# Attention score stack re-laid into two head classes on separate row ranges, with the row-maximum matmuls split over two PE row tiles and issued in pairs

A Trainium2 kernel in raw Bass, reviewed for correctness before it was run.

## The reference

~~~python
import numpy as np
import jax
import jax.numpy as jnp
def _softmax(x, axis=-1):
    return jax.nn.softmax(x, axis=axis)
def _gelu(x):
    return jax.nn.gelu(x, approximate=True)
def _silu(x):
    return jax.nn.silu(x)
def _sigmoid(x):
    return jax.nn.sigmoid(x)
def _layernorm(x, axis=-1, eps=1e-05):
    m = jnp.mean(x, axis=axis, keepdims=True)
    v = jnp.var(x, axis=axis, keepdims=True)
    return (x - m) / jnp.sqrt(v + eps)
def _scatter_add(tgt, idx, src, axis=0):
    return tgt.at[idx].add(src)
def _segment_sum(src, seg, n):
    return jax.ops.segment_sum(src, seg, n)
kernel_name = 'mk_prb_d1_jaxref_r8_150ec5'
def setup_inputs(seed: int=0):
    np.random.seed(seed)
    _w = jnp.asarray
    def _L0_attn_setup():
        import jax, jax.numpy as jnp
        import numpy as np
        B, S, D, H = (2, 128, 128, 16)
        DK = D // H
        DE = D // 8
        SCALE = 1.0 / float(np.sqrt(DK))
        def _reference_tuple_inner(X, Wq, Wk, Wv, Wo, We):
            b, s, d = X.shape
            h, dk = (H, d // H)
            ctx = X @ We.T
            influence = jnp.einsum('bqe,bke->bqk', ctx, ctx)
            def heads(W):
                return (X @ W.T).reshape(b, s, h, dk).transpose(0, 2, 1, 3)
            Q, K, V = (heads(Wq), heads(Wk), heads(Wv))
            scores = jnp.einsum('bhqd,bhkd->bhqk', Q, K) * SCALE + 0.1 * influence[:, None]
            attn = jax.nn.softmax(scores, axis=-1)
            out = jnp.einsum('bhqk,bhkd->bhqd', attn, V)
            out = out.transpose(0, 2, 1, 3).reshape(b, s, d) @ Wo.T
            return (out, attn)
        key = jax.random.key(seed)
        ks = jax.random.split(key, 6)
        p = lambda k, shape: jax.random.normal(k, shape, dtype=jnp.float32) * 0.02
        return {'X': jax.random.normal(ks[0], (B, S, D), dtype=jnp.float32), 'Wq': p(ks[1], (D, D)), 'Wk': p(ks[2], (D, D)), 'Wv': p(ks[3], (D, D)), 'Wo': p(ks[4], (D, D)), 'We': p(ks[5], (DE, D))}
    _L0_attn_in = _L0_attn_setup()
    def _L0_ffn_setup():
        import jax, jax.numpy as jnp
        import numpy as np
        NUM_EXPERTS = 8
        TOP_K = 2
        key = jax.random.key(seed)
        ks = jax.random.split(key, 6)
        B, S, D, F = (2, 256, 128, 512)
        E = NUM_EXPERTS
        sd = 1.0 / np.sqrt(D)
        sf = 1.0 / np.sqrt(F)
        return {'x': jax.random.normal(ks[0], (B, S, D), dtype=jnp.float32), 'gate_w': jax.random.normal(ks[1], (E, D), dtype=jnp.float32) * sd, 'w1': jax.random.uniform(ks[2], (F, E, D), dtype=jnp.float32, minval=-sd, maxval=sd), 'b1': jax.random.uniform(ks[3], (E, F), dtype=jnp.float32, minval=-sd, maxval=sd), 'w2': jax.random.uniform(ks[4], (D, E, F), dtype=jnp.float32, minval=-sf, maxval=sf), 'b2': jax.random.uniform(ks[5], (E, D), dtype=jnp.float32, minval=-sf, maxval=sf)}
    _L0_ffn_in = _L0_ffn_setup()
    _d = {'L0_attn_X': _L0_attn_in['X'], 'L0_attn_Wq': _L0_attn_in['Wq'], 'L0_attn_Wk': _L0_attn_in['Wk'], 'L0_attn_Wv': _L0_attn_in['Wv'], 'L0_attn_Wo': _L0_attn_in['Wo'], 'L0_attn_We': _L0_attn_in['We'], 'L0_ffn_gate_w': _L0_ffn_in['gate_w'], 'L0_ffn_w1': _L0_ffn_in['w1'], 'L0_ffn_b1': _L0_ffn_in['b1'], 'L0_ffn_w2': _L0_ffn_in['w2'], 'L0_ffn_b2': _L0_ffn_in['b2']}
    _x0 = _d['L0_attn_X']
    _d['L0_attn_X'] = jax.random.normal(jax.random.fold_in(jax.random.key(seed), 1), (32, 256, 128), dtype=_x0.dtype)
    del _x0
    return _d
def reference(L0_attn_X, L0_attn_Wq, L0_attn_Wk, L0_attn_Wv, L0_attn_Wo, L0_attn_We, L0_ffn_gate_w, L0_ffn_w1, L0_ffn_b1, L0_ffn_w2, L0_ffn_b2):
    def _L0_attn_ref(X, Wq, Wk, Wv, Wo, We):
        import jax, jax.numpy as jnp
        import numpy as np
        B, S, D, H = (2, 128, 128, 16)
        DK = D // H
        DE = D // 8
        SCALE = 1.0 / float(np.sqrt(DK))
        def _reference_tuple_inner(X, Wq, Wk, Wv, Wo, We):
            b, s, d = X.shape
            h, dk = (H, d // H)
            ctx = X @ We.T
            influence = jnp.einsum('bqe,bke->bqk', ctx, ctx)
            def heads(W):
                return (X @ W.T).reshape(b, s, h, dk).transpose(0, 2, 1, 3)
            Q, K, V = (heads(Wq), heads(Wk), heads(Wv))
            scores = jnp.einsum('bhqd,bhkd->bhqk', Q, K) * SCALE + 0.1 * influence[:, None]
            attn = jax.nn.softmax(scores, axis=-1)
            out = jnp.einsum('bhqk,bhkd->bhqd', attn, V)
            out = out.transpose(0, 2, 1, 3).reshape(b, s, d) @ Wo.T
            return (out, attn)
        return _reference_tuple_inner(X, Wq, Wk, Wv, Wo, We)[0]
    def _L0_ffn_ref(x, gate_w, w1, b1, w2, b2):
        import jax, jax.numpy as jnp
        import numpy as np
        NUM_EXPERTS = 8
        TOP_K = 2
        logits = jnp.einsum('bsd,ed->bse', x, gate_w)
        probs = jax.nn.softmax(logits, axis=-1)
        topk_probs, topk_idx = jax.lax.top_k(probs, TOP_K)
        oh = jax.nn.one_hot(topk_idx, NUM_EXPERTS, dtype=x.dtype)
        h = jnp.einsum('bsd,fed,bske->bskf', x, w1, oh)
        h = h + jnp.take(b1, topk_idx, axis=0)
        h = jax.nn.gelu(h)
        y = jnp.einsum('bskf,def,bske->bskd', h, w2, oh)
        y = y + jnp.take(b2, topk_idx, axis=0)
        out = jnp.sum(y * topk_probs[..., None], axis=-2)
        return out
    x = L0_attn_X
    xn = _layernorm(x, axis=-1)
    x = x + _L0_attn_ref(xn, L0_attn_Wq, L0_attn_Wk, L0_attn_Wv, L0_attn_Wo, L0_attn_We) + _L0_ffn_ref(xn, L0_ffn_gate_w, L0_ffn_w1, L0_ffn_b1, L0_ffn_w2, L0_ffn_b2)
    return x
_drawn_inputs = setup_inputs
def setup_inputs(seed=0):
    import zlib
    import numpy as np
    out = dict(_drawn_inputs(seed))
    spreads = {}
    factors = {'L0_attn_Wq': 8.0,
     'L0_attn_Wk': 8.0,
     'L0_attn_Wv': 8.0,
     'L0_attn_Wo': 8.0,
     'L0_attn_We': 8.0,
     'L0_ffn_b1': 6.983,
     'L0_ffn_b2': 4.924}
    for name, (base, spread) in spreads.items():
        noise = np.random.default_rng([zlib.crc32(name.encode()), seed]).standard_normal(out[name].shape)
        drawn = base * np.exp(spread * noise) if base else spread * noise
        out[name] = jnp.asarray(drawn.astype(out[name].dtype))
    for name, factor in factors.items():
        out[name] = (out[name] * factor).astype(out[name].dtype)
    return out
~~~

## The kernel before

This version passed the check below.

Parts that the change does not touch are left out, as marked.

~~~python
from contextlib import ExitStack
import concourse.bass as bass
from concourse import mybir
F32 = mybir.dt.float32
F16 = mybir.dt.float16
I32 = mybir.dt.int32
U32 = mybir.dt.uint32
ALU = mybir.AluOpType
ACT = mybir.ActivationFunctionType
AX = mybir.AxisListType
P = 128
D = 128
B = 32
S = 256
H = 16
DK = D // H
DE = D // 8
NE = 8
FF = 512
FC = FF // P
NT = B * S // P
EPS = 1e-5
SLOT = 256
ET = -(-(2 * B * S) // SLOT) + NE
NA = 8
VB = 272
DIGIT = 3
ROWS = 3 * DK + 3 * DE
WCH = 1024
WS = 2.0 ** 8
FS = 2.0 ** 10
SCALE = DK ** -0.5
CTX = (0.1 / SCALE) ** 0.5
RW = 2 * D + 2
LAG = 2
ZROWS = 9
RANGES = ((0, 16), (16, 32), (32, 64))
START = 4
HALF = B // 2
NW = 3 * D + 32
CQ, CK, CV, CE, CG = 0, D, 2 * D, 3 * D, 3 * D + DE
TERMS = ((0, 0), (0, 1), (1, 0))
# ... lines 43 to 53 left out
ALL = dict.fromkeys("plmxoc", True)
def attention_steps(eng, b0, body):
# ... lines 56 to 60 left out
    for k in range(b0 + HALF - 4, b0 + HALF + 2):
        body(Step(k // 2, k % 2), attention_flags(k, b0), k)
def expert_steps(body, expert_of=lambda t: None, first=-1, last=ET, e=None):
    for t in range(first, last + 1):
        e, e_before = (expert_of(t) if 0 <= t < ET else None), e
# ... lines 66 to 76 left out
def build(nc, X, Wsmall, Wo, W12, B1, B2, out):
    with ExitStack() as ctx:
        def sb(name, shape, dt):
            return ctx.enter_context(nc.sbuf_tensor(name, shape, dt))
        def sem(name):
            return ctx.enter_context(nc.semaphore(name))
        slots_x = nc.dram_tensor("slots_x", [ET * SLOT, RW // 2], F32, kind="Internal").ap()
        slots_y = nc.dram_tensor("slots_y", [ET * SLOT, D], F32, kind="Internal").ap()
        qk_dram = nc.dram_tensor("qk_dram", [2, 3 * DK, H * 2 * S], F16, kind="Internal").ap()
        ctx_dram = nc.dram_tensor("ctx_dram", [2, B // 2, 2 * DE, 6 * S], F16, kind="Internal").ap()
        x = sb("x", [P, NT, D], F32)
        rows = sb("rows", [P, NT, RW], F16)
        xT = sb("xT", [P, 2, B * S], F16)
        w12 = sb("w12", [P, 2, 2 * NE * FF], F16)
        w_stage = sb("w_stage", [P, WCH], F32)
        w1, w2 = w12[:, :, 0:NE * FF], w12[:, :, NE * FF:2 * NE * FF]
        ws = sb("ws", [P, 2, NW], F16)
        wo = sb("wo", [P, D], F32)
        b1 = sb("b1", [P, NE * FC], F32)
        stack = sb("stack", [P, 2, H, 2, S], F16)
        A = sb("A", [P, NA, 2, S], F32)
        V = sb("V", [P, 2, 4 * VB], F32)
        O = sb("O", [P, 2, 2, S], F32)
# ... lines 100 to 163 left out
        MX = [ctx.enter_context(nc.psum_tensor(f"mx{i}", [P, 1024], F32)) for i in range(2)]
        bank = [w[:, 512 * i:512 * i + 512] for w in MX for i in range(2)]
        bank += [ctx.enter_context(nc.psum_tensor(f"bank{i}", [P, 512], F32)) for i in range(4, 8)]
        EX, PV, MISC = bank[4:6], bank[6], bank[7]
        def head_values(par, c, g, i):
            at_ = VB * (2 * c + g % 2) - 16 * (g % 2) + 32 * (4 * (g // 2) + i)
            return V[:, par, at_:at_ + 32]
        s_x = [sem(f"s_x{q}") for q in range(4)]
        s_ws, s_small, s_wst, s_b2 = sem("s_ws"), sem("s_small"), sem("s_wst"), sem("s_b2")
        s_xn, s_xa, s_whi, s_wlo, s_cntr, s_earlier, s_place = (sem(n) for n in ("s_xn", "s_xa", "s_whi", "s_wlo", "s_cntr", "s_earlier", "s_place"))
        s_wsc = sem("s_wsc")
        s_te, s_tile = sem("s_te"), sem("s_tile")
        s_pd, s_prob, s_prob1 = sem("s_pd"), sem("s_prob"), sem("s_prob1")
        s_const, s_zero, s_post = sem("s_const"), sem("s_zero"), sem("s_post")
        s_hiw, s_low = sem("s_hiw"), sem("s_low")
        s_d, s_var, s_sd, s_rstd, s_hi, s_rows, s_tr, s_xt, s_gate = (sem(n) for n in ("s_d", "s_var", "s_sd", "s_rstd", "s_hi", "s_rows", "s_tr", "s_xt", "s_gate"))
        s_sub, s_exp8, s_m, s_cnt, s_routed, s_scat = (sem(n) for n in ("s_sub", "s_exp8", "s_m", "s_cnt", "s_routed", "s_scat"))
        s_qk, s_hq, s_lq, s_cx, s_ch, s_cl, s_v, s_vc = (sem(n) for n in ("s_qk", "s_hq", "s_lq", "s_cx", "s_ch", "s_cl", "s_v", "s_vc"))
        s_wr = [sem(f"s_wr{i}") for i in range(2)]
        s_st = [[sem(f"s_st{i}_{g}") for g in range(2)] for i in range(2)]
        s_mr = [[sem(f"s_mr{i}_{a}") for a in range(2)] for i in range(2)]
        s_mx, s_red, s_mt = (sem(n) for n in ("s_mx", "s_red", "s_mt"))
        s_ex, s_xp, s_pv, s_pe = (sem(n) for n in ("s_ex", "s_xp", "s_pv", "s_pe"))
        s_ot, s_rd, s_on, s_oT, s_oTe, s_wo, s_acc = (sem(n) for n in ("s_ot", "s_rd", "s_on", "s_oT", "s_oTe", "s_wo", "s_acc"))
# ... lines 188 to 195 left out
        NCONST, NPOST, NPROB, NRANK = 32, 5, 3, 12
        NG = NT // 4
        NCH = 2 * NE * FF // WCH
# ... lines 199 to 206 left out
        def clear(eng, n0, n1):
            dst = slots_x.rearrange("(p n r) c -> p n (r c)", p=P, r=ZROWS)[:, n0:n1]
            eng.dma_start(dst, zeros.unsqueeze(1).to_broadcast([P, n1 - n0, ZROWS * RW // 2])).then_inc(s_zero, 16)
        @block.sync
        def _(sp):
            sp.dma_start(ws_stage, Wsmall).then_inc(s_ws, 16)
            for q, sm in enumerate(s_x):
                n = slice(q * NT // 4, (q + 1) * NT // 4)
                sp.dma_start(x[:, n, :], X.rearrange("(t p) d -> p t d", p=P)[:, n, :]).then_inc(sm, 16)
            sp.dma_start(wo[:, :], Wo).then_inc(s_small, 16)
            sp.dma_start(b1[:, :], B1).then_inc(s_small, 16)
            sp.dma_start(w_stage[:, :], W12[:, 0:WCH]).then_inc(s_wst, 16)
            sp.wait_ge(s_post, NPOST)
            def context(r):
                sp.wait_ge(s_cl, r + 1)
                for q in range(2):
                    lo, hi = (part_c[r][:, a:a + 1, q * S:(q + 1) * S] for a in range(2))
                    dst = ctx_dram[q, 4 * r:4 * r + 4].rearrange("i c (m t) -> (i c) m t", m=6)
                    sp.dma_start(dst[:, 1:5], hi.to_broadcast([P, 4, S])).then_inc(s_cw[r], 16)
                    sp.dma_start(dst[:, 0:6:5], lo.to_broadcast([P, 2, S])).then_inc(s_cw[r], 16)
            def load(half2, par2, g):
                heads = slice(8 * g, 8 * g + 8)
                c = ctx_dram[par2, half2:half2 + 1, 0:DE] if isinstance(half2, int) else ctx_dram[par2, bass.ds(half2, 1), 0:DE]
                c = c.rearrange("o c (n t) -> (o c n) t", n=3)
                sp.dma_start(stack[3 * DK:ROWS, par2, heads, :, :], c.unsqueeze(1).to_broadcast([3 * DE, 8, 2 * S])).then_inc(s_st[par2][g], 16)
                sp.wait_ge(s_wr[par2], 64 * (half2 + 1))
                sp.dma_start(stack[0:3 * DK, par2, heads, :, :], qk_dram[par2, :, 16 * g * S:16 * (g + 1) * S].rearrange("r (h c) -> r h c", h=8)).then_inc(s_st[par2][g], 16)
            def write(par3, n_hq, n_lq):
                q = qk_dram[par3]
                part = 2 * S * P
                sp.wait_ge(s_hq, n_hq)
                sp.dma_start(bass.AP(q.tensor, q.offset + part, [[2 * S, P], [S, 2], [1, S]]), hi_qk[:, :, :]).then_inc(s_wr[par3], 16)
                sp.dma_start(bass.AP(q.tensor, q.offset, [[2 * S, P], [2 * part + S, 2], [1, S]]), hi_qk[:, :, :]).then_inc(s_wr[par3], 16)
                sp.wait_ge(s_lq, n_lq)
                for side in range(2):
                    sp.dma_start(bass.AP(q.tensor, q.offset + (S if side else 2 * part), [[2 * S, P], [1, S]]), lo_qk[:, side, :]).then_inc(s_wr[par3], 16)
            write(0, 1, 1)
            clear(sp, 8, 10)
            context(0)
            sp.wait_ge(s_cw[0], 64)
            for g in range(2):
                load(0, 0, g)
            write(1, 2, 2)
            clear(sp, 10, 14)
            context(1)
            clear(sp, 14, 16)
            context(2)
            context(3)
            def shift_rows(a, b1_, par1):
                sp.wait_ge(s_mt, 2 * b1_ + a + 1)
                for c in range(2):
                    sp.dma_start(stack[ROWS:ROWS + 1, par1, 8 * a:8 * a + 8, 0, c * P:(c + 1) * P], mT[8 * c:8 * c + 8, par1, a, :]).then_inc(s_mr[par1][a], 16)
            xs = slots_x.rearrange("(n s p) c -> n p s c", s=2, p=P)
            ys = slots_y.rearrange("(n s p) d -> n p s d", s=2, p=P)
            def fetch(n):
                if n >= 4:
                    sp.wait_ge(s_ft, n - 3)
                    sp.wait_ge(s_sp, n - 3)
                sp.dma_start(xr32[n % 4], xs[n]).then_inc(s_xr[n % 4], 16)
            def attend(s, f, k, first_half=True):
                b, par, half = s.at(0)
                b1_, par1, _ = s.at(1)
                b2_, par2, half2 = s.at(2)
                b3_, par3, half3 = s.at(3)
                if k == 1:
                    for r in range(1, 4):
                        sp.wait_ge(s_cw[r], 64)
                for g in range(2):
                    if k == HALF - 1 and g == 1:
                        sp.wait_ge(s_scat, 16 * 2 * NT)
                        for n in range(4):
                            fetch(n)
                        sp.dma_start(b2, B2.to_broadcast([P, NE * D])).then_inc(s_b2, 16)
                    if f["l"]:
                        if k is None or k >= 0:
                            sp.wait_ge(s_ex, 16 * b + 8 * g + 8)
                        load(half2, par2, g)
                    if f["m"]:
                        shift_rows(g, b1_, par1)
                    if g == 0 and f["p"]:
                        n_hq, n_lq, n_st = (v if isinstance(v, int) else sp.to_reg(v) for v in (b3_ + 1, b3_ + 1, 32 * half3))
                        if k is None or b3_ >= 2:
                            for h in range(2):
                                sp.wait_ge(s_st[par3][h], n_st)
                        write(par3, n_hq, n_lq)
                c = low_chunk(s, k, first_half)
                if c is not None:
                    sp.wait_ge(s_wlo, 2 * c + 2)
                    src = W12[:, (c + 1) * WCH:(c + 2) * WCH] if isinstance(c, int) else W12[:, bass.ds((c + 1) * WCH, WCH)]
                    sp.dma_start(w_stage[:, :], src).then_inc(s_wst, 16)
# ... lines 297 to 303 left out
            def store(n, buf):
                sp.wait_ge(s_yp, n + 1)
                dst = ys[n] if isinstance(n, int) else ys[bass.ds(n, 1)].rearrange("n p s d -> (n p) s d")
                sp.dma_start(dst, ye[buf]).then_inc(s_ys[buf], 16)
            expert_steps(expert)
            store(ET - 1, (ET - 1) % 4)
            out_v = out.rearrange("(n s p) d -> n p s d", s=2, p=P)
            def attend_store(s, f, k):
                attend(s, f, k, False)
                if f["c"]:
                    b = s.at(-2)[0]
                    sp.wait_ge(s_acc, b + 1 if isinstance(b, int) else sp.to_reg(b + 1))
                    for n in (b - HALF, b):
                        if isinstance(n, int):
                            sp.dma_start(out_v[n], x[:, 2 * n:2 * n + 2, :]).then_inc(s_out, 16)
                        else:
                            sp.dma_start(out_v[bass.ds(n, 1)].rearrange("n p s d -> (n p) s d"), x[:, bass.ds(2 * n, 2), :]).then_inc(s_out, 16)
            attention_steps(sp, HALF, attend_store)
            sp.wait_ge(s_out, 16 * B)
        @block.gpsimd
        def _(pool):
            c = [0]
            def const(ins, wait=False):
                c[0] += 1
                ins.then_inc(s_const, 1)
                if wait:
                    pool.wait_ge(s_const, c[0])
            const(pool.memset(ident[:, :], 0.0))
            const(pool.memset(ident16[:, :], 0.0))
            const(pool.memset(before[:, :], 1.0))
            const(pool.memset(ones16[:, :], 1.0), wait=True)
            for m in (ident, ident16):
                const(pool.affine_select(out=m[:, :], in_=m[:, :], compare_op=ALU.not_equal, fill=1.0, base=0,
# ... lines 337 to 339 left out
            const(pool.iota(tile_no[:, :], pattern=[[0, 1]], base=0, channel_multiplier=1))
            const(pool.memset(digits[:, :], 0.0), wait=True)
            const(pool.tensor_copy(tile_t[:, :], tile_no[:, :]))
            for j in range(4):
                const(pool.affine_select(out=digits[:, :], in_=digits[:, :], compare_op=ALU.not_equal, fill=float(2 ** (DIGIT * j)), base=-j,
                                         pattern=[[-4, ET // 4]], channel_multiplier=1), wait=True)
            const(pool.memset(zeros, 0.0))
            const(pool.memset(lower[:, :, :], 0.0), wait=True)
            for e in range(NE):
                const(pool.memset(first[:, e:e + 1], float(NE - e)))
            for e in range(1, NE):
                const(pool.memset(lower[:, e, 0:e], 1.0))
            const(pool.memset(cnt8[:, :, :], 0.0), wait=True)
            assert c[0] == NCONST
            for par in range(2):
                pool.memset(stack[64:ROWS + 1, par, :, 1, :], -1.0).then_inc(s_post, 1)
                pool.wait_ge(s_post, par + 1)
            pool.memset(mx[:, :, :], 0.0).then_inc(s_post, 1)
            pool.memset(V[:, :, :], 0.0).then_inc(s_post, 1)
            pool.wait_ge(s_post, 4)
            for par in range(2):
                ins = pool.memset(V[:, par, :].rearrange("p (n j) -> p n j", n=4)[:, :, 0:256].rearrange("p n (j d) -> p n j d", d=32)[:, :, :, DK:DK + 1], 1.0)
            ins.then_inc(s_post, 1)
            chain = [0]
            def link(ins):
                chain[0] += 1
                ins.then_inc(s_pd, 1)
                pool.wait_ge(s_pd, chain[0])
            def sum_experts(out_, v, into):
# ... lines 369 to 371 left out
            for g in range(NG):
# ... lines 373 to 377 left out
                for j in range(2):
                    t = 4 * g + j
                    ins = pool.tensor_scalar(xn32[g % 4][:, j, :], x[:, t, :], mean[:, t:t + 1], rstd[:, t:t + 1], ALU.subtract, ALU.mult)
                ins.then_inc(s_xn, 1)
            pool.wait_ge(s_exp8, 1)
            sum_experts(top, Ex, Ex)
# ... lines 384 to 465 left out
        def _(act):
# ... lines 467 to 510 left out
            context_hi(3)
            act.wait_ge(s_post, NPOST)
            experts = Experts(nc, act, tile_e[0:1, 1, :], FC)
            def turned_tokens(n):
                act.wait_ge(s_ft, n + 1)
                if n >= 2:
                    act.wait_ge(s_fu, 4 * n - 4)
                act.activation(xt[n % 2].rearrange("p a s -> p (a s)"), bank[4 + n % 2][:, 0:SLOT].bitcast(F16), ACT.Copy).then_inc(s_fx, 1)
            def attend(s, f, k, first_half=True):
                b, par, half = s.at(0)
# ... lines 521 to 524 left out
                for u in range(8):
# ... lines 526 to 539 left out
                    if f["x"]:
                        for n in (2 * u, 2 * u + 1):
                            act.wait_ge(s_ex, 16 * b + n + 1)
                            if k == 0 and n == 0:
                                act.wait_ge(s_zero, 64)
                            if k != 0 or g >= 2:
                                act.wait_ge(s_pv, 4 * b + g - 1)
                            if k == 0 and n == NA // 2:
                                for sm in s_cw:
                                    act.wait_ge(sm, 64)
                            act.activation(A[:, n % NA, :, :].rearrange("p h s -> p (h s)"), EX[n % 2][:, :], ACT.Exp, scale=SCALE).then_inc(s_xp, 1)
                    if u == 1 and f["p"]:
                        act.wait_ge(s_qk, b3_ + 1)
                        if k is None or b3_ >= 1:
                            act.wait_ge(s_wr[1 - par3], 64 * (s.at(2)[2] + 1))
                        act.activation(hi_qk[:, :, :].rearrange("p a t -> p (a t)"), MISC[:, :], ACT.Copy, scale=1 / WS).then_inc(s_hq, 1)
                    if k == -1 and u == 5:
                        act.wait_ge(s_sub, 3)
                        act.activation(Ex, Dl, ACT.Exp, scale=1 / WS).then_inc(s_exp8, 1)
                        act.wait_ge(s_sub, 4)
                        act.activation(second, second, ACT.Exp, scale=1 / WS).then_inc(s_exp8, 1)
                    if u == 3 and f["m"]:
                        act.wait_ge(s_v, b1_ + 1)
                        if k is None or b1_ >= 2:
                            act.wait_ge(s_pv, 4 * b1_ - 4)
                        act.activation(V[:, par1, :].rearrange("p (n j) -> p n j", n=4)[:, :, 0:256].rearrange("p n (j d) -> p n j d", d=32)[:, :, :, 0:DK],
                                       MISC[:, 0:S].rearrange("p (n j d) -> p n j d", n=4, d=DK), ACT.Copy, scale=1 / WS).then_inc(s_vc, 1)
                    if u == 2 and c_lo is not None:
                        act.activation(w_stage[:, :], w_stage[:, :], ACT.Copy, scale=FS).then_inc(s_wsc, 1)
# ... lines 569 to 571 left out
                    if u == 6 and ch is not None:
                        act.wait_ge(s_wst, 16 * (ch + 1))
                        dst = w12[:, 0, ch * WCH:(ch + 1) * WCH] if isinstance(ch, int) else w12[:, 0, bass.ds(ch * WCH, WCH)]
                        act.activation(dst, w_stage[:, :], ACT.Copy, scale=FS).then_inc(s_whi, 1)
                    if u == 7 and f["o"]:
                        act.wait_ge(s_oT, bo + 1)
# ... lines 578 to 581 left out
            def expert(quad, r, a, b, c, e, e_before):
# ... lines 583 to 585 left out
                if b:
                    if not isinstance(t, int) or t >= 2:
                        act.wait_ge(s_fl, 2 * t - 2)
                    for fc in range(FC):
                        if fc == 2 and a:
                            turned_tokens(t + 1)
                        act.wait_ge(s_fu, 4 * t + fc + 1)
                        act.activation(h32[r % 2][:, fc, :], bank[fc][:, 0:SLOT], ACT.Gelu_apprx_tanh, bias=b1[:, bass.ds(e + fc, 1)], scale=1 / FS).then_inc(s_fg, 1)
            expert_steps(expert, experts.of, 0)
            attention_steps(act, HALF, lambda s, f, k: attend(s, f, k, False))
        @block.vector
        def _(dve):
            chain = [0]
            def link(ins, n=1):
                chain[0] += n
                ins.then_inc(s_d, 1)
                dve.wait_ge(s_d, chain[0])
            def then(ins):
                chain[0] += 1
                ins.then_inc(s_d, 1)
            dve.wait_ge(s_hiw, 1)
            dve.scalar_tensor_tensor(out=ws[:, 1, :], in0=ws_stage, scalar=WS, in1=ws[:, 0, :], op0=ALU.mult, op1=ALU.subtract).then_inc(s_low, 1)
            flat = lambda v: v.rearrange("p t e -> p (t e)")
            def measure(q):
                dve.wait_ge(s_x[q], 16)
                for t in range(q * NT // 4, (q + 1) * NT // 4):
                    ins = dve.bn_stats(stats[:, t, :], x[:, t, :])
                then(ins)
            def spread(h):
                half = slice(*RANGES[h])
# ... lines 616 to 699 left out
            def prefix():
                dve.wait_ge(s_cnt, 1)
                counts = MISC[0:NT, 0:NE]
                dve.tensor_copy(cnt16[:, :], counts).then_inc(s_earlier, 1)
                dve.tensor_tensor(earlier, before[0:NT, 0:NT].unsqueeze(2).to_broadcast([NT, NT, NE]), counts.unsqueeze(1).to_broadcast([NT, NT, NE]), ALU.mult).then_inc(s_earlier, 1)
            def counted():
                dve.wait_ge(s_cnt, 2)
# ... lines 707 to 719 left out
            def tile_words():
                dve.wait_ge(s_tile, 1)
                for i, unit in enumerate((FF, FC)):
                    dve.tensor_scalar(tile_e[:, i, :], MISC[0:1, 0:ET // 4], float(unit), None, ALU.mult).then_inc(s_routed, 1)
            c_rd = 0
            experts = Experts(nc, dve, tile_e[0:1, 1, :], FC)
            def attend(s, f, k, first_half=True):
                b, par, half = s.at(0)
                b1_, par1, half1 = s.at(1)
                for u in range(8):
# ... lines 730 to 732 left out
                        prefix()
                    if k == 0 and u == 0:
                        counted()
                    if k == 0 and u == 2:
                        probs()
                    if k == 0 and u == 4:
                        tile_experts()
                    if k == 0 and u == 7:
                        tile_words()
                    if u == 1 and f["c"]:
                        bc = s.at(-2)[0]
                        if not first_half:
                            dve.wait_ge(s_sum, bc - HALF + 1)
                        dve.wait_ge(s_wo, bc + 1)
                        xs_ = x[:, 2 * bc:2 * bc + 2, :] if isinstance(bc, int) else x[:, bass.ds(2 * bc, 2), :]
                        dve.tensor_tensor(xs_, xs_, MISC[:, S:2 * S].rearrange("p (q d) -> p q d", q=2), ALU.add).then_inc(s_acc, 1)
                    if f["m"]:
                        g, qt = u // 2, u % 2
                        a = g // 2
                        dve.wait_ge(s_mx, 8 * b1_ + u + 1)
                        dve.tensor_reduce(mx[:, a, 8 * qt + 4 * (g % 2):8 * qt + 4 * (g % 2) + 4], MX[u % 2][:, :].rearrange("q (h k) -> q h k", h=4), AX.X, ALU.max).then_inc(s_red, 1)
                        if u in (3, 7):
                            dve.wait_ge(s_red, 8 * b1_ + 4 * a + 4)
                            if k is None or b1_ >= 2:
                                dve.wait_ge(s_mr[par1][a], 32 * half1)
                            for i in range(4):
                                ins = dve.transpose(mT[:, par1, a, 32 * i:32 * i + 32], mx[32 * i:32 * i + 32, a, :])
                            ins.then_inc(s_mt, 1)
                    if u == 2 and f["p"]:
                        b3_ = s.at(3)[0]
                        dve.wait_ge(s_hq, b3_ + 1)
                        dve.scalar_tensor_tensor(out=lo_qk[:, :, :].rearrange("p a t -> p (a t)"), in0=MISC[:, :], scalar=1 / WS,
                                                 in1=hi_qk[:, :, :].rearrange("p a t -> p (a t)"), op0=ALU.mult, op1=ALU.subtract).then_inc(s_lq, 1)
                    if u == 5 and f["o"]:
                        bo = s.at(-1)[0]
                        dve.wait_ge(s_ot, bo + 1)
                        v = MISC[:, :].rearrange("q (h r) -> q h r", r=16)
                        dve.reciprocal(rden[:, :], v[:, :, DK]).then_inc(s_rd, 1)
                        dve.wait_ge(s_rd, bo + 1 + c_rd)
                        if k is None or bo >= 1:
                            dve.wait_ge(s_oT, bo)
                        dve.tensor_tensor(o_n[:, :, :, :].rearrange("p q h d -> p (q h) d"), v[:, :, 0:DK], rden[:, :].unsqueeze(2).to_broadcast([P, 2 * H, DK]), ALU.mult).then_inc(s_on, 1)
                    if first_half and k == HALF and u == 1:
                        dve.wait_ge(s_whi, NCH)
# ... lines 777 to 779 left out
            def expert(quad, r, a, b, c, e, e_before):
                t = 4 * quad + r
                static = isinstance(t, int)
                if b:
                    par = r % 2
                    for hf in range(2):
# ... lines 786 to 788 left out
                        hi, lo, h = (v[:, 2 * hf:2 * hf + 2, :] for v in (hp[par][:, 0], hp[par][:, 1], h32[par]))
                        dve.tensor_copy(hi, h).then_inc(s_fh, 1)
                        dve.wait_ge(s_fh, 2 * t + hf + 1)
                        dve.tensor_tensor(lo, h, hi, ALU.subtract).then_inc(s_fl, 1)
                if c:
                    n, par = t - 1, (r - 1) % 2
# ... lines 795 to 797 left out
                    dve.scalar_tensor_tensor(out=ye[(r - 1) % 4], in0=bank[6 + par][:, 0:2 * D].rearrange("p (s d) -> p s d", s=2), scalar=1 / FS,
                                             in1=b2[:, bass.ds(e_before * (D // FC), D)].unsqueeze(1).to_broadcast([P, 2, D]), op0=ALU.mult, op1=ALU.add).then_inc(s_fy, 1)
            dve.wait_ge(s_post, NPOST)
            attention_steps(dve, 0, attend)
            dve.wait_ge(s_b2, 16)
# ... lines 803 to 805 left out
        def _(pe):
# ... lines 807 to 845 left out
            def drained(u, s, f, k):
# ... lines 847 to 852 left out
                while True:
# ... lines 854 to 861 left out
                    if got:
                        sm, v = got
                        if not isinstance(v, int) or v > 0:
                            pe.wait_ge(sm, v)
                        return
                    at_ -= 1
# ... lines 868 to 870 left out
            def attend(s, f, k):
# ... lines 872 to 875 left out
                def values(bb, pp, g):
# ... lines 877 to 882 left out
                    for c in range(2):
                        for i in range(4):
                            mm = pe.matmul(PV[32 * i:32 * i + 32, 0:S], head_values(pp, c, g, i), A[:, (4 * g + 2 * c + i // 2) % NA, i % 2, :],
                                           start=(e == 0 and c == 0), stop=(e == 1 and c == 1))
                    mm.then_inc(s_pv, 1)
                if k == -1:
                    pe.wait_ge(s_xt, 2 * NG)
                if k == HALF + 1 and phase[0] == 0:
                    for sm, n in ((s_red, 8 * (HALF + 1)), (s_wlo, 2 * NCH)):
                        pe.wait_ge(sm, n)
                    chosen.append(expert_steps(expert, experts.of, 0, 0))
                opening = k == HALF and phase[0] == 1
                for u in range(8):
                    g, c = u // 2, u % 2
                    def shifted(p):
                        n = 2 * u + p
                        if p == 0 and u in (0, 4):
                            pe.wait_ge(s_mr[par][u // 4], 32 * (half + 1))
                        if not isinstance(b, int) or 16 * b + n >= 2:
                            pe.wait_ge(s_xp, 16 * b + n - 1)
                        for i in range(2):
                            h = 4 * g + 2 * p + i
                            mm = pe.matmul(EX[p][:, i * S:(i + 1) * S], stack[0:ROWS + 1, par, h, 1, c * P:(c + 1) * P], stack[0:ROWS + 1, par, h, 0, :], start=True, stop=True)
                        mm.then_inc(s_ex, 1)
                    def plain(p):
                        if p == 0 and u in (0, 4):
                            pe.wait_ge(s_st[par1][g // 2], 32 * (half1 + 1))
                        if p == 0 and (not isinstance(b1_, int) or 8 * b1_ + u >= 2):
                            pe.wait_ge(s_red, 8 * b1_ + u - 1)
                        for i in range(2):
                            h = 4 * g + 2 * p + i
                            mm = pe.matmul(MX[u % 2][:, (2 * p + i) * S:(2 * p + i + 1) * S], stack[0:ROWS, par1, h, 0, c * P:(c + 1) * P], stack[0:ROWS, par1, h, 1, :], start=True, stop=True)
                        if p == 1:
                            mm.then_inc(s_mx, 1)
                    if opening and u == 0:
                        for p in range(2):
                            shifted(p)
                        expert_steps(expert, experts.of, ET, ET, chosen.pop())
                        pe.wait_ge(s_fg, FC * ET)
                    for p in range(2):
                        if f["m"]:
                            plain(p)
                        if f["x"] and not (opening and u == 0):
                            shifted(p)
                    if u == 0 and f["c"]:
                        drained(0, s, f, k)
                        for q in range(2):
                            mm = pe.matmul(MISC[:, S + q * P:S + (q + 1) * P], oT[:, q * P:(q + 1) * P], wo[:, :], start=True, stop=True)
                        mm.then_inc(s_wo, 1)
                    if u == 0 and f["o"]:
                        values(bo, paro, 3)
                    if k == HALF and phase[0] == 0 and u == 2:
# ... lines 935 to 947 left out
                    if u == 3 and f["m"]:
                        drained(3, s, f, k)
                        for q in range(2):
                            for n, (pa, pb) in enumerate(TERMS):
                                mm = pe.matmul(MISC[:, q * P:(q + 1) * P], xcols(pa, b1_, P, q * P), ws[:, pb, CV:CV + D], start=(n == 0), stop=(n == 2))
                        mm.then_inc(s_v, 1)
                    if k == 0 and u == 6:
                        pe.wait_ge(s_vc, 2)
                        pe.wait_ge(s_te, 1)
                        pe.matmul(MISC[0:1, 0:ET // 4], tile_of[0:ET, 0:1], digits[:, :], start=True, stop=True).then_inc(s_tile, 1)
                    if k == -1:
                        pe.wait_ge(s_m, 1)
                        for n in range(2):
                            pe.matmul(EX[0][:, :], ws[:, 0, 0:P], xT[:, 0, 0:2 * S], start=True, stop=True)
                    if k == -1 and u == 5:
                        pe.wait_ge(s_vc, 1)
                        pe.wait_ge(s_m, 2)
                        for e in range(NE):
                            mm = pe.matmul(MISC[0:NT, e:e + 1], picked[:, :].rearrange("p (t e) -> p t e", e=NE)[:, :, e], ones16[:, 0:1], start=True, stop=True)
                        mm.then_inc(s_cnt, 1)
                    if k == -1 and u == 7:
                        pe.wait_ge(s_earlier, 2)
# ... lines 970 to 982 left out
                    if u == 7 and f["o"]:
                        drained(7, s, f, k)
                        for q in range(2):
                            mm = pe.transpose(MISC[:, q * P:(q + 1) * P], o_n[:, q, :, :].rearrange("p h d -> p (h d)"), ident[:, :])
                        mm.then_inc(s_oT, 1)
            def expert(quad, r, a, b, c, e, e_before):
                t = 4 * quad + r
                static = isinstance(t, int)
                if a:
# ... lines 992 to 996 left out
                    for part in range(2):
                        for h in range(2):
                            mm = pe.transpose(v[:, part * SLOT + h * P:part * SLOT + (h + 1) * P], xr[r4][:, h, 2 + part * D:2 + (part + 1) * D], ident16[:, :])
                    mm.then_inc(s_ft, 1)
                if b:
                    pe.wait_ge(s_fx, t + 1)
                    for fc in range(FC):
                        if not static or t >= 1:
                            pe.wait_ge(s_fg, 4 * t + fc - 3)
                        for n, (pa, pb) in enumerate(TERMS):
                            mm = pe.matmul(bank[fc][:, 0:SLOT], w1[:, pa, bass.ds(e + fc * P, P)], xt[r % 2][:, pb, :], start=(n == 0), stop=(n == 2))
                        mm.then_inc(s_fu, 1)
                if c:
                    n, par = t - 1, (r - 1) % 2
                    if not static or n >= 2:
                        pe.wait_ge(s_fy, n - 1)
                    for hf in range(2):
                        pe.wait_ge(s_fl, 2 * n + 1 + hf)
                        for h in range(2):
                            for fc in (2 * hf, 2 * hf + 1):
                                for m, (pa, pb) in enumerate(TERMS):
                                    mm = pe.matmul(bank[6 + par][:, h * D:(h + 1) * D], hp[par][:, pa, fc, h * P:(h + 1) * P], w2[:, pb, bass.ds(e_before + fc * P, P)],
                                                   start=(h == 0 and fc == 0 and m == 0), stop=(h == 1 and fc == FC - 1 and m == 2))
                    mm.then_inc(s_fd, 1)
            attention_steps(pe, 0, attend)
            for sm, n in ((s_pe, 2 * HALF), (s_vc, HALF + 1), (s_lq, HALF + 3), (s_oTe, HALF), (s_acc, HALF)):
                pe.wait_ge(sm, n)
            chosen.append(expert_steps(expert, experts.of, 1, ET - 1, chosen.pop()))
            pe.wait_ge(s_fx, ET)
            phase[0] = 1
            attention_steps(pe, HALF, attend)
def kernel(L0_attn_X, L0_attn_Wq, L0_attn_Wk, L0_attn_Wv, L0_attn_Wo, L0_attn_We, L0_ffn_gate_w, L0_ffn_w1, L0_ffn_b1, L0_ffn_w2, L0_ffn_b2):
    import numpy as np
    import concourse.bacc as bacc
    from concourse.bass_utils import run_bass_kernel_spmd
    wv = np.asarray(L0_attn_Wv).reshape(2, 2, 4, DK, D).transpose(1, 0, 2, 3, 4).reshape(D, D)
    wq, wk = (np.asarray(w).reshape(H, DK, D).transpose(1, 0, 2).reshape(D, D) for w in (L0_attn_Wq, L0_attn_Wk))
    turned = [np.asarray(w).T for w in (wq, wk, wv, L0_attn_We, L0_ffn_gate_w, np.zeros((32 - DE - NE, D), np.float32))]
    w2 = np.asarray(L0_ffn_w2).transpose(1, 2, 0).reshape(NE, FC, P, D).transpose(2, 0, 1, 3).reshape(P, NE * FF)
    w1 = np.asarray(L0_ffn_w1).transpose(2, 1, 0).reshape(D, NE * FF)
    arrays = {
        "x": np.asarray(L0_attn_X).reshape(B * S, D),
        "wsmall": np.concatenate(turned, axis=1),
        "wo": np.asarray(L0_attn_Wo).T.reshape(2, 2, 4, DK, D).transpose(0, 2, 1, 3, 4).reshape(D, D),
        "w12": np.concatenate([w1, w2], axis=1),
        "b1": np.asarray(L0_ffn_b1).reshape(NE * FC, P).T,
# ... lines 1043 to 1046 left out
    ins = [nc.dram_tensor(n, list(a.shape), mybir.dt.from_np(a.dtype), kind="ExternalInput").ap() for n, a in arrays.items()]
    out = nc.dram_tensor("out_rows", [B * S, D], F32, kind="ExternalOutput").ap()
# ... lines 1049 to 1052 left out
~~~

## The change

The row-maximum pass only needs a shift close to the true maximum, so it can contract over fewer rows than the pass that feeds the exponential. The sixteen heads are permuted into two classes. One class keeps its q/k and high context rows at partitions 0 to 40, the other at 72 to 112, and the remaining context rows are shared at 40 to 72. The maximum pass then uses rows 0:64 for one class and 64:112 for the other, so two matmuls can run side by side in different row groups and write different PSUM banks. Rows that a class does not use are filled once with zeros, so the full 113-row exponent pass still gives the exact scores.

~~~diff
--- before.py
+++ after.py
@@ -24,9 +24,11 @@
 ET = -(-(2 * B * S) // SLOT) + NE
 NA = 8
 VB = 272
 DIGIT = 3
-ROWS = 3 * DK + 3 * DE
+QROW, CROW, REST = (0, 9 * DK), (3 * DK, 12 * DK), 5 * DK
+MROWS = ((0, 8 * DK), (8 * DK, 14 * DK))
+SHIFT = 112
 WCH = 1024
 WS = 2.0 ** 8
 FS = 2.0 ** 10
 SCALE = DK ** -0.5
@@ -82,9 +84,10 @@
             return ctx.enter_context(nc.semaphore(name))
         slots_x = nc.dram_tensor("slots_x", [ET * SLOT, RW // 2], F32, kind="Internal").ap()
         slots_y = nc.dram_tensor("slots_y", [ET * SLOT, D], F32, kind="Internal").ap()
         qk_dram = nc.dram_tensor("qk_dram", [2, 3 * DK, H * 2 * S], F16, kind="Internal").ap()
-        ctx_dram = nc.dram_tensor("ctx_dram", [2, B // 2, 2 * DE, 6 * S], F16, kind="Internal").ap()
+        ctx_high = nc.dram_tensor("ctx_high", [2, B // 2, 2 * DE, 2 * S], F16, kind="Internal").ap()
+        ctx_rest = nc.dram_tensor("ctx_rest", [2, B // 2, 2 * DE, 4 * S], F16, kind="Internal").ap()
         x = sb("x", [P, NT, D], F32)
         rows = sb("rows", [P, NT, RW], F16)
         xT = sb("xT", [P, 2, B * S], F16)
         w12 = sb("w12", [P, 2, 2 * NE * FF], F16)
@@ -174,8 +177,9 @@
         s_wsc = sem("s_wsc")
         s_te, s_tile = sem("s_te"), sem("s_tile")
         s_pd, s_prob, s_prob1 = sem("s_pd"), sem("s_prob"), sem("s_prob1")
         s_const, s_zero, s_post = sem("s_const"), sem("s_zero"), sem("s_post")
+        s_fill = sem("s_fill")
         s_hiw, s_low = sem("s_hiw"), sem("s_low")
         s_d, s_var, s_sd, s_rstd, s_hi, s_rows, s_tr, s_xt, s_gate = (sem(n) for n in ("s_d", "s_var", "s_sd", "s_rstd", "s_hi", "s_rows", "s_tr", "s_xt", "s_gate"))
         s_sub, s_exp8, s_m, s_cnt, s_routed, s_scat = (sem(n) for n in ("s_sub", "s_exp8", "s_m", "s_cnt", "s_routed", "s_scat"))
         s_qk, s_hq, s_lq, s_cx, s_ch, s_cl, s_v, s_vc = (sem(n) for n in ("s_qk", "s_hq", "s_lq", "s_cx", "s_ch", "s_cl", "s_v", "s_vc"))
@@ -216,22 +220,29 @@
             sp.dma_start(wo[:, :], Wo).then_inc(s_small, 16)
             sp.dma_start(b1[:, :], B1).then_inc(s_small, 16)
             sp.dma_start(w_stage[:, :], W12[:, 0:WCH]).then_inc(s_wst, 16)
             sp.wait_ge(s_post, NPOST)
+            sp.wait_ge(s_fill, 1)
             def context(r):
                 sp.wait_ge(s_cl, r + 1)
                 for q in range(2):
                     lo, hi = (part_c[r][:, a:a + 1, q * S:(q + 1) * S] for a in range(2))
-                    dst = ctx_dram[q, 4 * r:4 * r + 4].rearrange("i c (m t) -> (i c) m t", m=6)
-                    sp.dma_start(dst[:, 1:5], hi.to_broadcast([P, 4, S])).then_inc(s_cw[r], 16)
-                    sp.dma_start(dst[:, 0:6:5], lo.to_broadcast([P, 2, S])).then_inc(s_cw[r], 16)
+                    high, rest = (c[q, 4 * r:4 * r + 4].rearrange("i c (m t) -> (i c) m t", t=S) for c in (ctx_high, ctx_rest))
+                    sp.dma_start(high, hi.to_broadcast([P, 2, S])).then_inc(s_cw[r], 16)
+                    sp.dma_start(rest[:, 1:3], hi.to_broadcast([P, 2, S])).then_inc(s_cw[r], 16)
+                    sp.dma_start(rest[:, 0:4:3], lo.to_broadcast([P, 2, S])).then_inc(s_cw[r], 16)
             def load(half2, par2, g):
-                heads = slice(8 * g, 8 * g + 8)
-                c = ctx_dram[par2, half2:half2 + 1, 0:DE] if isinstance(half2, int) else ctx_dram[par2, bass.ds(half2, 1), 0:DE]
-                c = c.rearrange("o c (n t) -> (o c n) t", n=3)
-                sp.dma_start(stack[3 * DK:ROWS, par2, heads, :, :], c.unsqueeze(1).to_broadcast([3 * DE, 8, 2 * S])).then_inc(s_st[par2][g], 16)
+                high, rest = (c[par2, half2:half2 + 1, 0:DE] if isinstance(half2, int) else c[par2, bass.ds(half2, 1), 0:DE] for c in (ctx_high, ctx_rest))
+                rest = rest.rearrange("o c (n t) -> (o c n) t", n=2).unsqueeze(1).to_broadcast([2 * DE, 8, 2 * S])
+                sp.dma_start(stack[REST:REST + 2 * DE, par2, 8 * g:8 * g + 8, :, :], rest).then_inc(s_st[par2][g], 16)
+                high = high.rearrange("o c t -> (o c) t").unsqueeze(1).to_broadcast([DE, 4, 2 * S])
+                for i in range(2):
+                    h0 = 8 * g + 4 * i
+                    sp.dma_start(stack[CROW[i]:CROW[i] + DE, par2, h0:h0 + 4, :, :], high).then_inc(s_st[par2][g], 16)
                 sp.wait_ge(s_wr[par2], 64 * (half2 + 1))
-                sp.dma_start(stack[0:3 * DK, par2, heads, :, :], qk_dram[par2, :, 16 * g * S:16 * (g + 1) * S].rearrange("r (h c) -> r h c", h=8)).then_inc(s_st[par2][g], 16)
+                for i in range(2):
+                    h0 = 8 * g + 4 * i
+                    sp.dma_start(stack[QROW[i]:QROW[i] + 3 * DK, par2, h0:h0 + 4, :, :], qk_dram[par2, :, 2 * h0 * S:2 * (h0 + 4) * S].rearrange("r (h c) -> r h c", h=4)).then_inc(s_st[par2][g], 16)
             def write(par3, n_hq, n_lq):
                 q = qk_dram[par3]
                 part = 2 * S * P
                 sp.wait_ge(s_hq, n_hq)
@@ -242,9 +253,9 @@
                     sp.dma_start(bass.AP(q.tensor, q.offset + (S if side else 2 * part), [[2 * S, P], [1, S]]), lo_qk[:, side, :]).then_inc(s_wr[par3], 16)
             write(0, 1, 1)
             clear(sp, 8, 10)
             context(0)
-            sp.wait_ge(s_cw[0], 64)
+            sp.wait_ge(s_cw[0], 96)
             for g in range(2):
                 load(0, 0, g)
             write(1, 2, 2)
             clear(sp, 10, 14)
@@ -254,9 +265,9 @@
             context(3)
             def shift_rows(a, b1_, par1):
                 sp.wait_ge(s_mt, 2 * b1_ + a + 1)
                 for c in range(2):
-                    sp.dma_start(stack[ROWS:ROWS + 1, par1, 8 * a:8 * a + 8, 0, c * P:(c + 1) * P], mT[8 * c:8 * c + 8, par1, a, :]).then_inc(s_mr[par1][a], 16)
+                    sp.dma_start(stack[SHIFT:SHIFT + 1, par1, 8 * a:8 * a + 8, 0, c * P:(c + 1) * P], mT[8 * c:8 * c + 8, par1, a, :]).then_inc(s_mr[par1][a], 16)
             xs = slots_x.rearrange("(n s p) c -> n p s c", s=2, p=P)
             ys = slots_y.rearrange("(n s p) d -> n p s d", s=2, p=P)
             def fetch(n):
                 if n >= 4:
@@ -269,9 +280,9 @@
                 b2_, par2, half2 = s.at(2)
                 b3_, par3, half3 = s.at(3)
                 if k == 1:
                     for r in range(1, 4):
-                        sp.wait_ge(s_cw[r], 64)
+                        sp.wait_ge(s_cw[r], 96)
                 for g in range(2):
                     if k == HALF - 1 and g == 1:
                         sp.wait_ge(s_scat, 16 * 2 * NT)
                         for n in range(4):
@@ -283,9 +294,9 @@
                         load(half2, par2, g)
                     if f["m"]:
                         shift_rows(g, b1_, par1)
                     if g == 0 and f["p"]:
-                        n_hq, n_lq, n_st = (v if isinstance(v, int) else sp.to_reg(v) for v in (b3_ + 1, b3_ + 1, 32 * half3))
+                        n_hq, n_lq, n_st = (v if isinstance(v, int) else sp.to_reg(v) for v in (b3_ + 1, b3_ + 1, 80 * half3))
                         if k is None or b3_ >= 2:
                             for h in range(2):
                                 sp.wait_ge(s_st[par3][h], n_st)
                         write(par3, n_hq, n_lq)
@@ -351,9 +362,9 @@
                 const(pool.memset(lower[:, e, 0:e], 1.0))
             const(pool.memset(cnt8[:, :, :], 0.0), wait=True)
             assert c[0] == NCONST
             for par in range(2):
-                pool.memset(stack[64:ROWS + 1, par, :, 1, :], -1.0).then_inc(s_post, 1)
+                pool.memset(stack[64:P, par, :, 1, :], -1.0).then_inc(s_post, 1)
                 pool.wait_ge(s_post, par + 1)
             pool.memset(mx[:, :, :], 0.0).then_inc(s_post, 1)
             pool.memset(V[:, :, :], 0.0).then_inc(s_post, 1)
             pool.wait_ge(s_post, 4)
@@ -545,9 +556,9 @@
                             if k != 0 or g >= 2:
                                 act.wait_ge(s_pv, 4 * b + g - 1)
                             if k == 0 and n == NA // 2:
                                 for sm in s_cw:
-                                    act.wait_ge(sm, 64)
+                                    act.wait_ge(sm, 96)
                             act.activation(A[:, n % NA, :, :].rearrange("p h s -> p (h s)"), EX[n % 2][:, :], ACT.Exp, scale=SCALE).then_inc(s_xp, 1)
                     if u == 1 and f["p"]:
                         act.wait_ge(s_qk, b3_ + 1)
                         if k is None or b3_ >= 1:
@@ -602,8 +613,13 @@
                 dve.wait_ge(s_d, chain[0])
             def then(ins):
                 chain[0] += 1
                 ins.then_inc(s_d, 1)
+            for par in range(2):
+                classes = stack[:, par].rearrange("r (a i h) s t -> r i a h s t", a=2, i=2)
+                dve.memset(classes[0:64, 1], 0.0)
+                ins = dve.memset(classes[64:P, 0, :, :, 0], 0.0)
+            ins.then_inc(s_fill, 1)
             dve.wait_ge(s_hiw, 1)
             dve.scalar_tensor_tensor(out=ws[:, 1, :], in0=ws_stage, scalar=WS, in1=ws[:, 0, :], op0=ALU.mult, op1=ALU.subtract).then_inc(s_low, 1)
             flat = lambda v: v.rearrange("p t e -> p (t e)")
             def measure(q):
@@ -738,27 +754,27 @@
                     if k == 0 and u == 4:
                         tile_experts()
                     if k == 0 and u == 7:
                         tile_words()
+                    if f["m"]:
+                        g, qt = u // 2, u % 2
+                        a = g // 2
+                        dve.wait_ge(s_mx, 8 * b1_ + u + 1)
+                        dve.tensor_reduce(mx[:, a, 8 * qt:8 * qt + 8].rearrange("q (i e w) -> q i e w", i=2, e=2)[:, :, g % 2], MX[u % 2][:, :].rearrange("q (i w k) -> q i w k", i=2, w=2), AX.X, ALU.max).then_inc(s_red, 1)
+                        if u in (3, 7):
+                            dve.wait_ge(s_red, 8 * b1_ + 4 * a + 4)
+                            if k is None or b1_ >= 2:
+                                dve.wait_ge(s_mr[par1][a], 32 * half1)
+                            for i in range(4):
+                                ins = dve.transpose(mT[:, par1, a, 32 * i:32 * i + 32], mx[32 * i:32 * i + 32, a, :])
+                            ins.then_inc(s_mt, 1)
                     if u == 1 and f["c"]:
                         bc = s.at(-2)[0]
                         if not first_half:
                             dve.wait_ge(s_sum, bc - HALF + 1)
                         dve.wait_ge(s_wo, bc + 1)
                         xs_ = x[:, 2 * bc:2 * bc + 2, :] if isinstance(bc, int) else x[:, bass.ds(2 * bc, 2), :]
                         dve.tensor_tensor(xs_, xs_, MISC[:, S:2 * S].rearrange("p (q d) -> p q d", q=2), ALU.add).then_inc(s_acc, 1)
-                    if f["m"]:
-                        g, qt = u // 2, u % 2
-                        a = g // 2
-                        dve.wait_ge(s_mx, 8 * b1_ + u + 1)
-                        dve.tensor_reduce(mx[:, a, 8 * qt + 4 * (g % 2):8 * qt + 4 * (g % 2) + 4], MX[u % 2][:, :].rearrange("q (h k) -> q h k", h=4), AX.X, ALU.max).then_inc(s_red, 1)
-                        if u in (3, 7):
-                            dve.wait_ge(s_red, 8 * b1_ + 4 * a + 4)
-                            if k is None or b1_ >= 2:
-                                dve.wait_ge(s_mr[par1][a], 32 * half1)
-                            for i in range(4):
-                                ins = dve.transpose(mT[:, par1, a, 32 * i:32 * i + 32], mx[32 * i:32 * i + 32, a, :])
-                            ins.then_inc(s_mt, 1)
                     if u == 2 and f["p"]:
                         b3_ = s.at(3)[0]
                         dve.wait_ge(s_hq, b3_ + 1)
                         dve.scalar_tensor_tensor(out=lo_qk[:, :, :].rearrange("p a t -> p (a t)"), in0=MISC[:, :], scalar=1 / WS,
@@ -900,30 +916,32 @@
                             pe.wait_ge(s_mr[par][u // 4], 32 * (half + 1))
                         if not isinstance(b, int) or 16 * b + n >= 2:
                             pe.wait_ge(s_xp, 16 * b + n - 1)
                         for i in range(2):
-                            h = 4 * g + 2 * p + i
-                            mm = pe.matmul(EX[p][:, i * S:(i + 1) * S], stack[0:ROWS + 1, par, h, 1, c * P:(c + 1) * P], stack[0:ROWS + 1, par, h, 0, :], start=True, stop=True)
+                            h = 8 * (g // 2) + 4 * p + 2 * (g % 2) + i
+                            mm = pe.matmul(EX[p][:, i * S:(i + 1) * S], stack[0:SHIFT + 1, par, h, 1, c * P:(c + 1) * P], stack[0:SHIFT + 1, par, h, 0, :], start=True, stop=True)
                         mm.then_inc(s_ex, 1)
-                    def plain(p):
-                        if p == 0 and u in (0, 4):
-                            pe.wait_ge(s_st[par1][g // 2], 32 * (half1 + 1))
-                        if p == 0 and (not isinstance(b1_, int) or 8 * b1_ + u >= 2):
-                            pe.wait_ge(s_red, 8 * b1_ + u - 1)
-                        for i in range(2):
-                            h = 4 * g + 2 * p + i
-                            mm = pe.matmul(MX[u % 2][:, (2 * p + i) * S:(2 * p + i + 1) * S], stack[0:ROWS, par1, h, 0, c * P:(c + 1) * P], stack[0:ROWS, par1, h, 1, :], start=True, stop=True)
-                        if p == 1:
-                            mm.then_inc(s_mx, 1)
+                    def plain(v):
+                        if v in (0, 4):
+                            pe.wait_ge(s_st[par1][v // 4], 80 * (half1 + 1))
+                        if not isinstance(b1_, int) or 8 * b1_ + v >= 2:
+                            pe.wait_ge(s_red, 8 * b1_ + v - 1)
+                        for p in range(2):
+                            for i, (r0, r1) in enumerate(MROWS):
+                                h = 8 * (v // 4) + 4 * i + 2 * (v // 2 % 2) + p
+                                mm = pe.matmul(MX[v % 2][:, (2 * i + p) * S:(2 * i + p + 1) * S], stack[r0:r1, par1, h, 0, v % 2 * P:(v % 2 + 1) * P], stack[r0:r1, par1, h, 1, :],
+                                               start=True, stop=True)
+                        mm.then_inc(s_mx, 1)
                     if opening and u == 0:
                         for p in range(2):
                             shifted(p)
                         expert_steps(expert, experts.of, ET, ET, chosen.pop())
                         pe.wait_ge(s_fg, FC * ET)
-                    for p in range(2):
-                        if f["m"]:
-                            plain(p)
-                        if f["x"] and not (opening and u == 0):
+                    if f["m"] and u % 2 == 0:
+                        for v in (u, u + 1):
+                            plain(v)
+                    if f["x"] and not (opening and u == 0):
+                        for p in range(2):
                             shifted(p)
                     if u == 0 and f["c"]:
                         drained(0, s, f, k)
                         for q in range(2):
@@ -1029,9 +1047,9 @@
     import numpy as np
     import concourse.bacc as bacc
     from concourse.bass_utils import run_bass_kernel_spmd
     wv = np.asarray(L0_attn_Wv).reshape(2, 2, 4, DK, D).transpose(1, 0, 2, 3, 4).reshape(D, D)
-    wq, wk = (np.asarray(w).reshape(H, DK, D).transpose(1, 0, 2).reshape(D, D) for w in (L0_attn_Wq, L0_attn_Wk))
+    wq, wk = (np.asarray(w).reshape(2, 2, 2, 2, DK, D).transpose(4, 0, 2, 1, 3, 5).reshape(D, D) for w in (L0_attn_Wq, L0_attn_Wk))
     turned = [np.asarray(w).T for w in (wq, wk, wv, L0_attn_We, L0_ffn_gate_w, np.zeros((32 - DE - NE, D), np.float32))]
     w2 = np.asarray(L0_ffn_w2).transpose(1, 2, 0).reshape(NE, FC, P, D).transpose(2, 0, 1, 3).reshape(P, NE * FF)
     w1 = np.asarray(L0_ffn_w1).transpose(2, 1, 0).reshape(D, NE * FF)
     arrays = {
~~~

## The check

The check is the build for the chip, then a run in the instruction-level simulator with its race detector on. The run must end, and the outputs must be finite and agree with the reference within bounds. The ways it can end:

A. it passes
B. a data race: two accesses to the same memory (SBUF, PSUM or DRAM) that nothing orders, a PSUM bank conflict among them
C. a semaphore race: a wait that different increments can meet, or an increment or clear that is not ordered with a wait and can change what the wait sees
D. deadlock or hang: instructions wait on each other for ever, whether the build finds the cycle, the simulator stops, or the run times out
E. NaN or inf turns up in an output or on the way
F. wrong values: finite, but they differ from the reference by more than the check allows
G. a read of memory that was never written or still holds another tile's data, or an access out of bounds
H. the build refuses the kernel: no space, an operand or instruction that the hardware rules do not allow, or a check of the builder such as low-precision accumulation
I. the chip stops the program with an error

## The review, before the run

**Row layout.** `QROW` is (0, 72), `CROW` is (24, 96), `REST` is 40 and `SHIFT` is 112.
- Class 0 slots load rows 0:24, 24:40 and 40:72. Class 1 slots load 40:72, 72:96 and 96:112.
- The exponent pass reads 0:113, so class 0 rows 72:112 and class 1 rows 0:40 must contribute nothing.
- `classes[64:P, 0, :, :, 0]` zeroes side 0 for class 0, where side 1 is a finite -1 from the Pool memset. `classes[0:64, 1]` zeroes both sides for class 1.
- No later DMA touches those rows. Row 112 has -1 on side 1 and the maximum on side 0. Every row read has been written.

**Fill ordering.** The fill increments `s_fill`, and sync waits for `s_fill` and `s_post` before any load. PE then waits on `s_st`, so the chain is complete. The DVE and Pool fills run unordered but touch disjoint bytes: side 0 against side 1 on rows 64 and up, and only DVE below row 64.

**Head permutation.** The weight transpose puts head (a,b,c,e) in slot 8a+4c+2b+e.
- `shifted` uses slot 8(g//2)+4p+2(g%2)+i, which is head 4g+2p+i, as before. `A`, `V` and `wo` therefore keep their order.
- `plain` writes block 2i+p for slot 8a+4i+2(g%2)+p.
- The reduce puts that at 8qt+4i+2(g%2)+w, which is slot order. `shift_rows` copies eight slots in the same order.

**Maximum pass.** Class 0 omits the last four context channels' low terms, and class 1 omits the first twelve. Only the small hi×lo products are lost. The shift is the same for all keys of a query, so softmax is unchanged and the exponent stays near or below zero.

**Semaphore totals.**
- `load` issues 1+2+2 DMAs, which is 80 per call. The waits are `80 * (half1 + 1)` and `80 * half3`. At k=-1, b3=2 gives 80, which the prologue loads meet.
- The next load on the same semaphore is behind `s_ex` of that batch, after PE's own wait.
- `context` issues 3 DMAs for each of 2 q, which is 96; all three visible waits say 96.
- `s_mx` still gets eight increments per batch.

**Context data.** `rest` holds lo, hi, hi, lo. With n=2 the rows are (lo,hi) and (hi,lo), and `ctx_high` gives (hi,hi). That is the same three-term product as before.

**PSUM.** Each `MX` tensor is two banks. Row tile 0 writes columns 0:512 and row tile 64 writes 512:1024, so different row tiles never share a bank; the Trainium skill's PSUM page names that as a collision. K=48 starting at partition 64 fits the 64-row group. `plain(v)` waits for `8 * b1_ + v - 1` reductions, which covers v-2, the last user of that `MX`. In the opening step, `s_fg` still precedes both plains.

**Deadlock.** This is the place that deserves the least trust. PE at even u now also issues `plain(u+1)`, which needs reduction u-1, one step earlier than before.
- u=2 needs m1. The diff puts m ahead of the `s_wo` block on DVE, and `plain(1)` is already issued at u=0.
- u=4 needs m3, behind the `s_hq` block at DVE u=2. That depends on the q/k matmul, which lies in left-out lines but must come before the value matmul at PE u=3.
- u=6 needs m5, and the output block at DVE u=5 comes after it.
- The next u=0 needs m7. `tile_words` waits on PE u=6, already past.
- No cycle found.

**Reuse of stack.** Loads for b+2 wait for `s_ex` of batch b, which follows that batch's plains in PE order. Row 112 is rewritten only after the earlier shifted matmuls.

**Builder.** The memsets start at partitions 0 and 64 with at most four free dimensions. The reduce maps [P,2,2,256] to [P,2,2].

**Remaining doubt.** Left-out lines could hold a stale count of 32 or 64, or a scratch view over `stack`. The visible waits on `s_zero` and `s_cw` before `A` is first written point to `A` as the home of that scratch.

Chances: A 0.81, B 0.04, C 0.02, D 0.04, E 0.01, F 0.04, G 0.01, H 0.02, I 0.01.

Forecast: A

## The result

The version passed the check. It also gave the right result on a Trainium2 chip.

## Which parts matter

Each of these was run through the same check:

- the change without its part at lines 606 to 760 (from `dve.wait_ge(s_hiw, 1)`) of the kernel before: deadlocked ("DeadlockException: Deadlock detected! / simulate(): machine quiescent with 24 timeline(s) still parked — deadlock: /   core 0 I-10223: parked on SemWait { wait: SyncWait { sync_type: semaphore, id: 132, ant_name: Some("s_rows"), wait_mode: sem_ge_imm, wait_value: Some(11), wait_reg: None }, receive_overhead_ns: 12 }")

## Why

**Result.** The version passed the check and gave the right result on a Trainium2 chip. One run left a part out, and it deadlocked.

**The left-out part.** Lines 606 to 760 hold the Vector fill with its `s_fill` increment, the new reduce view and the moved reduce block.
- On sync, `sp.wait_ge(s_fill, 1)` stands after `sp.wait_ge(s_post, NPOST)` and before `write(0, 1, 1)` and the first `context` and `load`.
- The only increment, `ins.then_inc(s_fill, 1)`, stands at the head of the Vector stream, before `dve.wait_ge(s_hiw, 1)`.
- With the part out, nothing raises `s_fill`. Sync stops there, and PE's later wait on `s_st` in `plain` cannot be met. That alone is enough for a deadlock.
- The waiter the tool printed is on `s_rows` at 11. Its link to sync is not traced here.

**Unused rows.** The exponent pass contracts `stack[0:SHIFT + 1, ...]` for both classes.
- Class 0 gets no load at 72:112. Side 0 is zero there and side 1 is -1 from Pool, so the product is zero.
- Class 1 gets no load at 0:40, and both sides are zero there.
- Row 112 needs -1 on side 1. It is there because the Pool fill became `stack[64:P, par, :, 1, :]`; the old end would have stopped at row 72.
- Clearing both sides in `classes[64:P, 0, :, :, 0]` would have collided with the Pool fill (not run).

**Head order.** The weights put head (a,b,c,e) in slot 8a+4c+2b+e. `shifted` reads slot `8 * (g // 2) + 4 * p + 2 * (g % 2) + i`, which is head 4g+2p+i. The order of `A`, `V` and `wo` is therefore unchanged. The reduce view `(i e w)` returns the maxima in slot order. Keeping the old contiguous output slice would have given half of the heads another head's shift (not run).

**Counts.** `load` issues 1+2+2 DMAs, so 80; the PE wait and `80 * half3` agree. `context` issues 3 for each of two q, so 96; the waits say 96. Each group of eight slots still maps to `u` 0–3 or 4–7, so the reload wait `16 * b + 8 * g + 8` still covers its readers.

**PSUM.** The row tile at 0 writes columns 0:512 of `MX`, the one at 64 writes 512:1024. These are different banks. The Trainium skill's PSUM page says that two row tiles writing one bank × quadrant at the same time raise an error. Grouping blocks as 2p+i would have mixed them (not run).

**Paired plains.** On PE, `plain(0)` and `plain(1)` stand at u=0 before the `s_wo` matmul, and the pair 2, 3 stands at u=2. On Vector, reduction 1 now precedes the `s_wo` wait at u=1. That wait needs PE u=0, and PE u=2 needs reduction 1, so every arrow points backwards. The old Vector order shows no cycle in the printed lines either: `s_wo` is raised at PE u=0, before u=2.

**Not settled.** The deadlock run does not separate the fill from the reduce view or the move, because the missing `s_fill` increment is enough by itself. No run shows whether the move is needed, what an unfilled row would do, or how close the reduced maximum comes to the true one.

## On a chip

This version also gave the right result on a Trainium2 chip, so little stays open for correctness on that run. A simulator pass alone would have left open whether the two row tiles truly run side by side without a collision; the PSUM page supplies the bank rule and the column split in `plain` meets it. How much time the pairing saves is shown by nothing here.

## The review in hindsight

The forecast A was right. It was decided by working the layout out row by row, by composing the weight permutation with the indices of `shifted`, `plain` and the reduce, and by counting 80 and 96 against the waits.

The review also worked through the place it trusted least, with one step resting on left-out lines, listing which reduction each PE pair needs and what stands before that reduction on Vector. One line there is right but does not show that the move is needed: "The diff puts m ahead of the `s_wo` block on DVE" is given as a reason the u=2 wait is safe. `s_wo` is raised at PE u=0, so by the printed lines the old order would satisfy u=2 as well.

The fill section names the `s_fill` chain correctly. The run without that part ended in a deadlock, as that chain allows.

## What to carry to other kernels

When operand rows are re-laid into classes, list for every row of the contraction who writes each side, and move every constant fill along with the row that depends on it. Count the DMAs of each helper again and compare the total with every wait on that semaphore. When matmuls are split over row tiles, check by column range that different row tiles write different PSUM banks. When a run with a part left out also removes the only increment of a semaphore that is still waited on, its deadlock tells nothing about the other lines in that part.
